# A change to a kernel

A Trainium2 kernel in raw Bass. Each change is traced through the code before it is run; then its result is given, and at the end why.

## The inputs

From the reference program:

~~~python
kernel_name = 'mk_gnn_preln_d1_gnn_r64_dbebd1'
_drawn_inputs = setup_inputs
def setup_inputs(seed: int=0):
    np.random.seed(seed)
    _w = jnp.asarray
    def _rec_inputs():
        import jax
        import jax.numpy as jnp
        _gk = jax.random.key(seed)
        x = -8.776e-05 + 1 * jax.random.normal(jax.random.fold_in(_gk, 1), (50000, 512), jnp.float32)
        src = jax.random.randint(jax.random.fold_in(_gk, 2), (12500,), 0, 50000, jnp.int32)
        dst = jnp.minimum((50000 * jax.random.uniform(jax.random.fold_in(_gk, 3), (12500,)) ** 2.0).astype(jnp.int32), 49999)
        _o = jnp.argsort(dst, stable=True)
        src = src[_o]
        dst = dst[_o]
        return (x, src, dst)
    x, src, dst = _rec_inputs()
    def _L0_gnn_setup():
        import jax, jax.numpy as jnp
        import numpy as np
        N_NODES = 10000
        N_EDGES = 2500
        D_FEAT = 512
        OUT_CH = 512
        key = jax.random.key(seed)
        k1, k2, k3, k4 = jax.random.split(key, 4)
        x = jax.random.normal(k1, (N_NODES, D_FEAT), dtype=jnp.float32)
        edge_index = jax.random.randint(k2, (N_EDGES, 2), 0, N_NODES, dtype=jnp.int64)
        W = jax.random.normal(k3, (OUT_CH, 2 * D_FEAT), dtype=jnp.float32) / np.sqrt(2 * D_FEAT)
        b = jax.random.normal(k4, (OUT_CH,), dtype=jnp.float32) * 0.01
        return {'x': x, 'edge_index': edge_index, 'num_local_nodes': N_NODES, 'W': W, 'b': b}
    _L0_gnn_all = _L0_gnn_setup()
    _L0_gnn_in = {k: v for k, v in _L0_gnn_all.items() if k in ('W', 'b')}
    del _L0_gnn_all
    return {'x': x, 'src': src, 'dst': dst, 'L0_gnn_W': _L0_gnn_in['W'], 'L0_gnn_b': _L0_gnn_in['b']}
def setup_inputs(seed=0):
    import zlib
    import numpy as np
    out = dict(_drawn_inputs(seed))
    spreads = {}
    factors = {'L0_gnn_b': 8.0}
    for name, (base, spread) in spreads.items():
        noise = np.random.default_rng([zlib.crc32(name.encode()), seed]).standard_normal(out[name].shape)
        drawn = base * np.exp(spread * noise) if base else spread * noise
        out[name] = jnp.asarray(drawn.astype(out[name].dtype))
    for name, factor in factors.items():
        out[name] = (out[name] * factor).astype(out[name].dtype)
    return out
~~~

## The kernel

This version passes the check below.

~~~python
import concourse.bass as bass
from concourse import mybir
from contextlib import ExitStack
def gnn_message_passing_kernel(
    nc: bass.Bass,
    x: bass.AP,
    node_cols: bass.AP,
    src_rows: bass.AP,
    w_chunks: bass.AP,
    bias: bass.AP,
    out: bass.AP,
):
    F32 = mybir.dt.float32
    F32R = mybir.dt.float32r
    I32 = mybir.dt.int32
    ALU = mybir.AluOpType
    ACT = mybir.ActivationFunctionType
    P = 128
    N, D = x.shape
    TILES = node_cols.shape[1] // 2
    OUT = bias.shape[1]
    SIDES = 2
    KD = D // P
    K = SIDES * KD
    EPS = 1e-5
    TRIPLES = 10
    FIRST3 = TILES - 2 - 3 * TRIPLES
    GROUPS = ([(f, 2) for f in range(0, FIRST3, 2)] + [(f, 3) for f in range(FIRST3, TILES - 2, 3)]
              + [(TILES - 2, 2)])
    W_LOADS = 4
    W_FIRST = 2
    XS = 8
    RAMP = 4
    RING = 52
    FIRST_ADD = 56
    ROWS = 4
    LANES = 32
    COPY_RUNS = 16
    COPY_ROWS = COPY_RUNS * 25
    COPIES = N // COPY_ROWS
    COPY_SLOTS = 5
    COPY_AHEAD = 3
    SMALL_ROUNDS = 2
    SMALL_PIECE = 5 * D * 4
    assert N % COPY_ROWS == 0 and COPIES % COPY_SLOTS == 0 and TILES % 8 == 2 and RING % 8 == 4 and OUT == D and D == 512
    assert FIRST_ADD <= RING + 4 <= TILES - 12 and FIRST3 >= RING + 12 and FIRST3 % 2 == 0 and TRIPLES % 2 == 0
    ctx = ExitStack()
    with ctx:
        def sb(name, shape, dt):
            return ctx.enter_context(nc.sbuf_tensor(name, shape, dt))
        def ps(name, shape):
            return ctx.enter_context(nc.psum_tensor(name, shape, F32))
        def sem(name):
            return ctx.enter_context(nc.semaphore(name))
        w_hi = sb("w_hi", [P, K, OUT], F32R)
        w_lo = sb("w_lo", [P, K, OUT], F32R)
        bias_bc = sb("bias_bc", [P, OUT], F32)
        node_i = sb("node_i", [P, 2 * TILES], I32)
        src_f = sb("src_f", [P, TILES], F32)
        spare_i = sb("spare_i", [P, 3], I32)
        spare_f = sb("spare_f", [P, 3], F32)
        to_spare = sb("to_spare", [P, TILES], F32)
        identity = sb("identity", [P, P], F32)
        earlier = sb("earlier", [P, 3 * P], F32)
        eps = sb("eps", [P, 1], F32)
        warm = sb("warm", [P, 1], F32)
        add_i = sb("add_i", [P, TILES], I32)
        xg = sb("xg", [P, XS, SIDES, D], F32)
        stats = sb("stats", [P, 2, SIDES, 6], F32)
        mean_var = sb("mean_var", [P, 2, SIDES, 2], F32)
        std = sb("std", [P, 2, SIDES], F32)
        rough = sb("rough", [P, 2, SIDES], F32)
        newton = sb("newton", [P, 2, 3, SIDES], F32)
        rstd = sb("rstd", [P, 2, SIDES], F32)
        neg_mean = sb("neg_mean", [P, 2, SIDES], F32)
        ht_hi = sb("ht_hi", [P, 2, SIDES, KD * P], F32R)
        ht_lo = sb("ht_lo", [P, 2, SIDES, KD * P], F32R)
        row_lanes = sb("row_lanes", [P, ROWS, 2 * P], I32)
        src_row = sb("src_row", [P, 3 * P], I32)
        same = sb("same", [P, 6, P], F32R)
        found = sb("found", [P, 3 * P], F32)
        count = sb("count", [P, 2], F32)
        move = sb("move", [P, 2], F32)
        zb = sb("zb", [P, OUT], F32)
        m_hi = sb("m_hi", [P, 3, OUT], F32R)
        m_lo = sb("m_lo", [P, 3, OUT], F32R)
        ring = sb("ring", [P, RING, OUT], F32)
        ht_ps = [[ps(f"ht_ps{b}{s}", [P, KD * P]) for s in range(SIDES)] for b in range(2)]
        z_ps = [ps(f"z_ps{b}", [P, OUT]) for b in range(2)]
        agg_ps = [ps(f"agg_ps{b}", [P, OUT]) for b in range(2)]
        nodes_loaded = sem("nodes_loaded")
        w_loaded = [sem(f"w_loaded{n}") for n in range(W_LOADS)]
        bias_loaded = sem("bias_loaded")
        copied = [sem(f"copied{j}") for j in range(COPY_SLOTS)]
        consts = sem("consts")
        eps_made = sem("eps_made")
        spare_made = sem("spare_made")
        x_arrived = [sem(f"x_arrived{b}") for b in range(XS)]
        first_arrived = [sem(f"first_arrived{s}") for s in range(SIDES)]
        first_mean = sem("first_mean")
        first_std = sem("first_std")
        first_rstd = sem("first_rstd")
        lanes_made = sem("lanes_made")
        row_arrived = [sem(f"row_arrived{b}") for b in range(ROWS)]
        row_spread = sem("row_spread")
        scattered = sem("scattered")
        src_cast = sem("src_cast")
        w_hi_ready = sem("w_hi_ready")
        w_lo_ready = sem("w_lo_ready")
        stats_done = sem("stats_done")
        var_ready = sem("var_ready")
        std_ready = sem("std_ready")
        rstd_done = sem("rstd_done")
        mean_ready = sem("mean_ready")
        centred = sem("centred")
        h_ready = sem("h_ready")
        transposed = sem("transposed")
        hi_ready = sem("hi_ready")
        lo_ready = sem("lo_ready")
        mm_done = sem("mm_done")
        biased = sem("biased")
        mhi_ready = sem("mhi_ready")
        mlo_ready = sem("mlo_ready")
        same_ready = sem("same_ready")
        counted = sem("counted")
        moved = sem("moved")
        add_ready = sem("add_ready")
        agg_done = sem("agg_done")
        ring_filled = sem("ring_filled")
        last_filled = sem("last_filled")
        def place(t, b):
            if not isinstance(t, int) or t < FIRST3:
                return b, t - b, 2
            if t >= TILES - 2:
                return 1 - b, t - b, 2
            pos = (t - FIRST3) % 3
            return pos, t - pos, 3
        def sums_before(t, b):
            pos, first, size = place(t, b)
            if isinstance(t, int) and first == 0:
                return 0
            last = place(first - 1, 1)[2] if isinstance(t, int) else 2
            return first - last + min(pos + 1, last)
        block = ctx.enter_context(nc.Block())
        @block.sync
        def _(sp):
            sp.dma_start(node_i[:, :], node_cols).then_inc(nodes_loaded, 16)
            w_of = w_chunks.rearrange("p (k o) -> p k o", o=OUT)
            for n in range(W_LOADS):
                if n == 2:
                    for side in range(SIDES):
                        sp.wait_ge(first_arrived[side], 16)
                ks = slice(n * K // W_LOADS, (n + 1) * K // W_LOADS)
                sp.dma_start(ring[:, ks, :], w_of[:, ks, :]).then_inc(w_loaded[n], 16)
            sp.dma_start(bias_bc[:, :], bias.to_broadcast([P, OUT])).then_inc(bias_loaded, 16)
            out_runs = out[0:N, :].rearrange("(c a b) d -> c a (b d)", a=COPY_RUNS, c=COPIES)
            x_runs = x.rearrange("(c a b) d -> c a (b d)", a=COPY_RUNS, c=COPIES)
            rounds = COPIES // COPY_SLOTS
            def copy(n, j, piece=None):
                if j >= COPY_AHEAD:
                    sp.wait_ge(copied[j - COPY_AHEAD], 16 * (n + 1))
                elif not (isinstance(n, int) and n == 0):
                    sp.wait_ge(copied[j - COPY_AHEAD + COPY_SLOTS], 16 * n)
                sp.dma_start(out_runs[COPY_SLOTS * n + j], x_runs[COPY_SLOTS * n + j], max_dma_last_dim=piece
                             ).then_inc(copied[j], 16)
            for n in range(SMALL_ROUNDS):
                for j in range(COPY_SLOTS):
                    copy(n, j, SMALL_PIECE)
            with sp.Fori(SMALL_ROUNDS, rounds) as n:
                for j in range(COPY_SLOTS):
                    copy(n, j)
            sp.wait_ge(scattered, 16 * TILES)
        @block.gpsimd
        def _(pool):
            def gather_side(t, s):
                b = t % XS
                if s == 0 and t >= RAMP:
                    pool.wait_ge(transposed, SIDES * (max(t - XS, (t - RAMP + 1) // 2) + 1))
                if t == 0 and s == 0:
                    pool.wait_ge(nodes_loaded, 16)
                column = s * TILES + t
                nc.gpsimd.indirect_dma_start(
                    out=xg[:, b, s, :], out_offset=None, in_=x,
                    in_offset=bass.IndirectOffsetOnAxis(ap=node_i[:, column:column + 1], axis=0),
                    bounds_check=last_node, oob_is_err=False
                ).then_inc(first_arrived[s] if t == 0 else x_arrived[b], 16)
            def add(group):
                first, size = GROUPS[group]
                if group == 0:
                    for j in range(COPY_SLOTS):
                        pool.wait_ge(copied[j], 16 * (COPIES // COPY_SLOTS))
                else:
                    pool.wait_ge(scattered, 16 * first)
                if group < len(GROUPS) - 1:
                    pool.wait_ge(add_ready, first + size)
                for t in range(first, first + size):
                    if group == len(GROUPS) - 1:
                        pool.wait_ge(add_ready, t + 1)
                    if t == TILES - 1:
                        pool.wait_ge(last_filled, 1)
                    else:
                        pool.wait_ge(ring_filled, t + 1)
                    nc.gpsimd.indirect_dma_start(
                        out=out, out_offset=bass.IndirectOffsetOnAxis(ap=add_i[:, t:t + 1], axis=0),
                        in_=ring[:, t % RING, :], in_offset=None, bounds_check=last_row,
                        compute_op=ALU.add).then_inc(scattered, 16)
            nc.gpsimd.memset(row_lanes[:, :, :], 0).then_inc(lanes_made, 1)
            last_node = pool.to_reg(N - 1)
            last_row = pool.to_reg(N + 3 * P - 1)
            nc.gpsimd.iota(spare_i[:, :], pattern=[[P, 3]], base=N, channel_multiplier=1).then_inc(spare_made, 1)
            nc.gpsimd.memset(eps[:, :], EPS).then_inc(eps_made, 1)
            nc.gpsimd.memset(identity[:, :], 0.0).then_inc(consts, 1)
            nc.gpsimd.memset(earlier[:, :], 1.0).then_inc(consts, 1)
            pool.wait_ge(consts, 2)
            nc.gpsimd.affine_select(out=identity[:, :], in_=identity[:, :], compare_op=ALU.not_equal, fill=1.0,
                                    base=0, pattern=[[-1, P]], channel_multiplier=1).then_inc(consts, 1)
            nc.gpsimd.affine_select(out=earlier[:, 2 * P:], in_=earlier[:, 2 * P:], compare_op=ALU.is_gt,
                                    fill=0.0, base=0, pattern=[[-1, P]], channel_multiplier=1
                                    ).then_inc(consts, 1)
            for t in range(FIRST_ADD):
                for s in range(SIDES):
                    gather_side(t, s)
            gathered = SIDES * FIRST_ADD
            for group, (first, size) in enumerate(GROUPS):
                add(group)
                if size == 3:
                    wanted = gathered + 3
                else:
                    wanted = SIDES * FIRST_ADD + 2 + min(group, 2) + group * 17 // 8
                while gathered < min(wanted, SIDES * TILES):
                    gather_side(gathered // SIDES, gathered % SIDES)
                    gathered += 1
        @block.vector
        def _(dve):
            def statistics(t, m):
                b = m % 2
                dve.wait_ge(x_arrived[m], 4 * (t - m) + (0 if m == 0 else 32))
                for s in range(SIDES):
                    nc.vector.bn_stats(stats[:, b, s, :], xg[:, m, s, :]).then_inc(stats_done, 1)
            def aggregate(t, b):
                if isinstance(t, int):
                    dve.wait_ge(stats_done, SIDES * (t + 1))
                for s in range(SIDES):
                    nc.vector.bn_aggr(mean_var[:, b, s, :], stats[:, b, s, :]).then_inc(var_ready, 1)
                dve.wait_ge(var_ready, SIDES * (t + 1))
                nc.vector.tensor_scalar(neg_mean[:, b, :], mean_var[:, b, :, 0], -1.0, None, ALU.mult
                                        ).then_inc(mean_ready, 1)
            def scales(t, b):
                dve.wait_ge(std_ready, t + 1)
                nc.vector.reciprocal(rough[:, b, :], std[:, b, :]).then_inc(rstd_done, 1)
                dve.wait_ge(rstd_done, 5 * t + 1)
                nc.vector.scalar_tensor_tensor(out=newton[:, b, 0, :], in0=mean_var[:, b, :, 1], scalar=EPS,
                                               in1=rough[:, b, :], op0=ALU.add, op1=ALU.mult
                                               ).then_inc(rstd_done, 1)
                dve.wait_ge(rstd_done, 5 * t + 2)
                nc.vector.tensor_tensor(newton[:, b, 1, :], newton[:, b, 0, :], rough[:, b, :], ALU.mult
                                        ).then_inc(rstd_done, 1)
                dve.wait_ge(rstd_done, 5 * t + 3)
                nc.vector.tensor_scalar(newton[:, b, 2, :], newton[:, b, 1, :], -0.5, 1.5, ALU.mult, ALU.add
                                        ).then_inc(rstd_done, 1)
                dve.wait_ge(rstd_done, 5 * t + 4)
                nc.vector.tensor_tensor(rstd[:, b, :], newton[:, b, 2, :], rough[:, b, :], ALU.mult
                                        ).then_inc(rstd_done, 1)
            def low_parts(t, b):
                for s in range(SIDES):
                    dve.wait_ge(hi_ready, SIDES * t + s + 1)
                    nc.vector.tensor_tensor(ht_lo[:, b, s, :], ht_ps[b][s][:, :], ht_hi[:, b, s, :].bitcast(F32),
                                            ALU.subtract).then_inc(lo_ready, 1)
            def add_bias(t, b):
                dve.wait_ge(mm_done, t + 1)
                if not isinstance(t, int):
                    dve.wait_ge(stats_done, SIDES * (t + 4))
                nc.vector.tensor_tensor(zb[:, :], z_ps[b][:, :], bias_bc[:, :], ALU.add).then_inc(biased, 1)
            def same_source(t, m):
                b = m % 2
                pos, first, size = place(t, b)
                if size == 3:
                    if b == 0 or pos == 0:
                        dve.wait_ge(row_arrived[m // 2], 2 * (t - m) + 16)
                    nc.vector.stream_shuffle(src_row[:, pos * P:(pos + 1) * P], row_lanes[:, m // 2, b * P:(b + 1) * P],
                                             [0] * LANES).then_inc(row_spread, 1)
                    dve.wait_ge(row_spread, t + 1)
                elif isinstance(t, int) and t == TILES - 2:
                    dve.wait_ge(row_arrived[m // 2], 2 * (t - m) + 16)
                    for half in range(2):
                        nc.vector.stream_shuffle(src_row[:, half * P:(half + 1) * P],
                                                 row_lanes[:, m // 2, (1 - half) * P:(2 - half) * P], [0] * LANES
                                                 ).then_inc(row_spread, 1)
                    dve.wait_ge(row_spread, t + 2)
                elif b == 0:
                    dve.wait_ge(row_arrived[m // 2], 2 * (t - m) + 16)
                    nc.vector.stream_shuffle(src_row[:, 0:2 * P], row_lanes[:, m // 2, :], [0] * LANES
                                             ).then_inc(row_spread, 2)
                    dve.wait_ge(row_spread, t + 2)
                if not (isinstance(t, int) and t < 2):
                    dve.wait_ge(agg_done, sums_before(t, b))
                width = (pos + 1) * P
                block = pos * (pos + 1) // 2
                row = src_row[:, 0:width]
                mine = src_f[:, bass.ds(t, 1)]
                nc.vector.tensor_scalar(same[:, block:block + pos + 1, :].rearrange("p a j -> p (a j)"), row, mine,
                                        None, ALU.is_equal).then_inc(same_ready, 1)
                nc.vector.scalar_tensor_tensor(out=found[:, 0:width], in0=row, scalar=mine,
                                               in1=earlier[:, 3 * P - width:], op0=ALU.is_equal, op1=ALU.mult,
                                               accum_out=count[:, b:b + 1]).then_inc(counted, 1)
            def lanes(t, b):
                dve.wait_ge(counted, t + 1)
                nc.vector.scalar_tensor_tensor(out=move[:, b:b + 1], in0=count[:, b:b + 1], scalar=0.5,
                                               in1=to_spare[:, bass.ds(t, 1)], op0=ALU.is_gt, op1=ALU.mult
                                               ).then_inc(moved, 1)
                dve.wait_ge(moved, t + 1)
                nc.vector.tensor_tensor(add_i[:, bass.ds(t, 1)], move[:, b:b + 1], src_f[:, bass.ds(t, 1)],
                                        ALU.add).then_inc(add_ready, 1)
            def message_low(t, b):
                pos = place(t, b)[0]
                dve.wait_ge(mhi_ready, t + 1)
                nc.vector.scalar_tensor_tensor(out=m_lo[:, pos, :], in0=zb[:, :], scalar=0.0,
                                               in1=m_hi[:, pos, :].bitcast(F32), op0=ALU.max, op1=ALU.subtract
                                               ).then_inc(mlo_ready, 1)
            def step(s, m):
                b = m % 2
                def has(d):
                    return not isinstance(s, int) or 0 <= s + d < TILES
                if has(2):
                    statistics(s + 2, (m + 2) % XS)
                if has(-1):
                    add_bias(s - 1, 1 - b)
                if has(2):
                    aggregate(s + 2, b)
                if has(-1):
                    same_source(s - 1, (m - 1) % XS)
                if isinstance(s, int) and s == 0:
                    low_parts(1, 1)
                if has(2):
                    scales(s + 2, b)
                if has(1) and not (isinstance(s, int) and s == 0):
                    low_parts(s + 1, 1 - b)
                if has(-1):
                    message_low(s - 1, 1 - b)
                    lanes(s - 1, 1 - b)
            dve.wait_ge(nodes_loaded, 16)
            dve.wait_ge(spare_made, 1)
            nc.vector.tensor_copy(src_f[:, :], node_i[:, 0:TILES]).then_inc(src_cast, 1)
            nc.vector.tensor_copy(spare_f[:, :], spare_i[:, :]).then_inc(src_cast, 1)
            dve.wait_ge(src_cast, 2)
            for b in range(2):
                nc.vector.scalar_tensor_tensor(out=to_spare[:, b:FIRST3:2], in0=src_f[:, b:FIRST3:2], scalar=-1.0,
                                               in1=spare_f[:, b:b + 1].to_broadcast([P, FIRST3 // 2]),
                                               op0=ALU.mult, op1=ALU.add).then_inc(src_cast, 1)
            for b in range(3):
                nc.vector.scalar_tensor_tensor(out=to_spare[:, FIRST3 + b:TILES - 2:3],
                                               in0=src_f[:, FIRST3 + b:TILES - 2:3], scalar=-1.0,
                                               in1=spare_f[:, b:b + 1].to_broadcast([P, TRIPLES]),
                                               op0=ALU.mult, op1=ALU.add).then_inc(src_cast, 1)
            nc.vector.scalar_tensor_tensor(out=to_spare[:, TILES - 2:], in0=src_f[:, TILES - 2:], scalar=-1.0,
                                           in1=spare_f[:, 0:2], op0=ALU.mult, op1=ALU.add).then_inc(src_cast, 1)
            def w_low_parts(first, end):
                for k in range(first, end):
                    dve.wait_ge(w_hi_ready, k + 1)
                    nc.vector.tensor_tensor(w_lo[:, k, :], ring[:, k, :], w_hi[:, k, :].bitcast(F32),
                                            ALU.subtract).then_inc(w_lo_ready, 1)
            def first_moments(s, mean_sem):
                dve.wait_ge(first_arrived[s], 16)
                nc.vector.bn_stats(stats[:, 0, s, :], xg[:, 0, s, :]).then_inc(stats_done, 1)
                dve.wait_ge(stats_done, s + 1)
                nc.vector.bn_aggr(mean_var[:, 0, s, :], stats[:, 0, s, :]).then_inc(var_ready, 1)
                dve.wait_ge(var_ready, s + 1)
                nc.vector.tensor_scalar(neg_mean[:, 0, s:s + 1], mean_var[:, 0, s, 0:1], -1.0, None, ALU.mult
                                        ).then_inc(mean_sem, 1)
            def first_scale(s, std_sem, rstd_sem):
                near = rough[:, 0, s:s + 1]
                dve.wait_ge(std_sem, 1)
                nc.vector.reciprocal(near, std[:, 0, s:s + 1]).then_inc(rstd_sem, 1)
                dve.wait_ge(rstd_sem, 1)
                nc.vector.scalar_tensor_tensor(out=newton[:, 0, 0, s:s + 1], in0=mean_var[:, 0, s, 1:2], scalar=EPS,
                                               in1=near, op0=ALU.add, op1=ALU.mult).then_inc(rstd_sem, 1)
                dve.wait_ge(rstd_sem, 2)
                nc.vector.tensor_tensor(newton[:, 0, 1, s:s + 1], newton[:, 0, 0, s:s + 1], near, ALU.mult
                                        ).then_inc(rstd_sem, 1)
                dve.wait_ge(rstd_sem, 3)
                nc.vector.tensor_scalar(newton[:, 0, 2, s:s + 1], newton[:, 0, 1, s:s + 1], -0.5, 1.5, ALU.mult,
                                        ALU.add).then_inc(rstd_sem, 1)
                dve.wait_ge(rstd_sem, 4)
                nc.vector.tensor_tensor(rstd[:, 0, s:s + 1], newton[:, 0, 2, s:s + 1], near, ALU.mult
                                        ).then_inc(rstd_sem, 1)
            def first_low_part(s):
                dve.wait_ge(hi_ready, s + 1)
                nc.vector.tensor_tensor(ht_lo[:, 0, s, :], ht_ps[0][s][:, :], ht_hi[:, 0, s, :].bitcast(F32),
                                        ALU.subtract).then_inc(lo_ready, 1)
            w_low_parts(0, W_FIRST)
            first_moments(0, first_mean)
            first_scale(0, first_std, first_rstd)
            first_moments(1, mean_ready)
            first_scale(1, std_ready, rstd_done)
            first_low_part(0)
            w_low_parts(W_FIRST, KD)
            first_low_part(1)
            statistics(1, 1)
            aggregate(1, 1)
            w_low_parts(KD, K)
            scales(1, 1)
            dve.wait_ge(bias_loaded, 16)
            dve.wait_ge(consts, 4)
            dve.wait_ge(src_cast, 8)
            for s in range(0, 3):
                step(s, s)
            rounds = (FIRST3 - 2) // XS
            with dve.Fori(3, 3 + XS * (rounds - 1) + 1, XS) as s:
                for d in range(XS):
                    step(s + d, (3 + d) % XS)
            for s in range(3 + XS * rounds, TILES + 1):
                step(s, s % XS)
            dve.wait_ge(agg_done, TILES)
            nc.vector.tensor_copy(ring[:, (TILES - 1) % RING, :], agg_ps[0][:, :]).then_inc(last_filled, 1)
        @block.scalar
        def _(act):
            def load_row(t, slot):
                act.dma_start(row_lanes[0::LANES, slot, :],
                              src_rows[0:1, bass.ds(t * P, 2 * P)].to_broadcast([P // LANES, 2 * P])
                              ).then_inc(row_arrived[slot], 16)
            def w_high_parts(first, end):
                for k in range(first, end):
                    if k % (K // W_LOADS) == 0:
                        act.wait_ge(w_loaded[k // (K // W_LOADS)], 16)
                    nc.scalar.copy(w_hi[:, k, :], ring[:, k, :]).then_inc(w_hi_ready, 1)
            def high_parts(t, b):
                for s in range(SIDES):
                    act.wait_ge(transposed, SIDES * t + s + 1)
                    if s == 0 and not (isinstance(t, int) and t < 2):
                        act.wait_ge(mm_done, t - 1)
                    nc.scalar.copy(ht_hi[:, b, s, :], ht_ps[b][s][:, :]).then_inc(hi_ready, 1)
            def centre(t, m):
                b = m % 2
                act.wait_ge(mean_ready, t + 1)
                for s in range(SIDES):
                    nc.scalar.activation(xg[:, m, s, :], xg[:, m, s, :], ACT.Relu, bias=neg_mean[:, b, s:s + 1]
                                         ).then_inc(centred, 1)
            def divide(t, m):
                b = m % 2
                act.wait_ge(rstd_done, 5 * (t + 1))
                for s in range(SIDES):
                    act.wait_ge(centred, SIDES * t + s + 1)
                    nc.scalar.activation(xg[:, m, s, :], xg[:, m, s, :], ACT.Copy, scale=rstd[:, b, s:s + 1]
                                         ).then_inc(h_ready, 1)
            def deviation(t, b):
                act.wait_ge(var_ready, SIDES * (t + 1))
                nc.scalar.activation(std[:, b, :], mean_var[:, b, :, 1], ACT.Sqrt, bias=eps[:, :]
                                     ).then_inc(std_ready, 1)
            def message_high(t, b):
                act.wait_ge(biased, t + 1)
                if not (isinstance(t, int) and t < 2):
                    act.wait_ge(agg_done, sums_before(t, b))
                nc.scalar.activation(m_hi[:, place(t, b)[0], :], zb[:, :], ACT.Relu).then_inc(mhi_ready, 1)
            def store_sum(t, bank, again):
                act.wait_ge(agg_done, t + 1)
                slot = t - RING if again else t
                nc.scalar.copy(ring[:, bass.ds(slot, 1), :].rearrange("p a o -> p (a o)"), agg_ps[bank][:, :]
                               ).then_inc(ring_filled, 1)
            def store_pair(t, again):
                if again:
                    act.wait_ge(scattered, 16 * (t - RING) + 32)
                for b in range(2):
                    store_sum(t + b, b, again)
            def step(s, m, again=False):
                b = m % 2
                def has(d):
                    return not isinstance(s, int) or 0 <= s + d < TILES
                triple = isinstance(s, int) and FIRST3 <= s - 4 < TILES - 2 and (s - 4 - FIRST3) % 3 == 0
                if triple:
                    act.wait_ge(scattered, 16 * (s - 1 - RING))
                    store_sum(s - 4, 0, True)
                    store_sum(s - 3, 1, True)
                    if s == TILES - 1:
                        store_sum(s - 2, 0, True)
                if has(1):
                    high_parts(s + 1, 1 - b)
                if has(-1):
                    message_high(s - 1, 1 - b)
                if has(2):
                    deviation(s + 2, b)
                    centre(s + 2, (m + 2) % XS)
                if triple and s < TILES - 1:
                    store_sum(s - 2, 0, True)
                if b and has(-3) and place(s - 3, 0)[2] == 2:
                    store_pair(s - 3, again)
                if b and has(-3) and has(2 * ROWS - 2):
                    act.wait_ge(counted, s - 1)
                    load_row(s + 2 * ROWS - 3, (m - 3) % XS // 2)
                if has(2):
                    divide(s + 2, (m + 2) % XS)
            act.wait_ge(lanes_made, 1)
            for pair in range(ROWS):
                load_row(2 * pair, pair)
            act.wait_ge(eps_made, 1)
            nc.scalar.activation(warm[:, :], eps[:, :], ACT.Sqrt)
            w_high_parts(0, W_FIRST)
            def first_centre(s, mean_sem, std_sem):
                act.wait_ge(var_ready, s + 1)
                nc.scalar.activation(std[:, 0, s:s + 1], mean_var[:, 0, s, 1:2], ACT.Sqrt, bias=eps[:, :]
                                     ).then_inc(std_sem, 1)
                act.wait_ge(mean_sem, 1)
                nc.scalar.activation(xg[:, 0, s, :], xg[:, 0, s, :], ACT.Relu, bias=neg_mean[:, 0, s:s + 1]
                                     ).then_inc(centred, 1)
            def first_divide(s, rstd_sem):
                act.wait_ge(rstd_sem, 5)
                act.wait_ge(centred, s + 1)
                nc.scalar.activation(xg[:, 0, s, :], xg[:, 0, s, :], ACT.Copy, scale=rstd[:, 0, s:s + 1]
                                     ).then_inc(h_ready, 1)
            def first_high_part(s):
                act.wait_ge(transposed, s + 1)
                nc.scalar.copy(ht_hi[:, 0, s, :], ht_ps[0][s][:, :]).then_inc(hi_ready, 1)
            first_centre(0, first_mean, first_std)
            first_divide(0, first_rstd)
            first_centre(1, mean_ready, std_ready)
            first_high_part(0)
            first_divide(1, rstd_done)
            w_high_parts(W_FIRST, KD)
            first_high_part(1)
            w_high_parts(KD, K)
            deviation(1, 1)
            centre(1, 1)
            divide(1, 1)
            for s in range(0, 3):
                step(s, s)
            with act.Fori(3, RING - XS, XS) as s:
                for d in range(XS):
                    step(s + d, (3 + d) % XS)
            for s in range(RING - 1, RING + 3):
                step(s, s % XS)
            rounds = (FIRST3 - RING - 2) // XS
            with act.Fori(RING + 3, RING + 3 + XS * (rounds - 1) + 1, XS) as s:
                for d in range(XS):
                    step(s + d, (RING + 3 + d) % XS, again=True)
            for s in range(RING + 3 + XS * rounds, TILES):
                step(s, s % XS, again=True)
            act.wait_ge(scattered, 16 * (TILES - RING))
            store_sum(TILES - 2, 1, True)
            step(TILES, TILES % XS, again=True)
        @block.tensor
        def _(pe):
            def transposes(t, m):
                b = m % 2
                for s in range(SIDES):
                    pe.wait_ge(h_ready, SIDES * t + s + 1)
                    if not (isinstance(t, int) and t < 2):
                        pe.wait_ge(lo_ready, SIDES * (t - 2) + s + 1)
                    for k in range(KD):
                        last = nc.tensor.transpose(ht_ps[b][s][:, k * P:(k + 1) * P],
                                                   xg[:, m, s, k * P:(k + 1) * P], identity[:, :])
                    last.then_inc(transposed, 1)
            def products(t, b, sides=(0, 1)):
                if not (isinstance(t, int) and t < 2):
                    pe.wait_ge(biased, t - 1)
                for s in sides:
                    pe.wait_ge(lo_ready, SIDES * t + s + 1)
                    for k in range(KD):
                        if isinstance(t, int) and t == 0:
                            pe.wait_ge(w_lo_ready, s * KD + k + 1)
                        hi = ht_hi[:, b, s, k * P:(k + 1) * P]
                        lo = ht_lo[:, b, s, k * P:(k + 1) * P]
                        c = s * KD + k
                        nc.tensor.matmul(z_ps[b][:, :], hi, w_hi[:, c, :], start=(c == 0), stop=False)
                        nc.tensor.matmul(z_ps[b][:, :], hi, w_lo[:, c, :], start=False, stop=False)
                        last = nc.tensor.matmul(z_ps[b][:, :], lo, w_hi[:, c, :], start=False, stop=(c == K - 1))
                if sides[-1] == 1:
                    last.then_inc(mm_done, 1)
            def sum_of(bank, terms):
                for n, (blk, pos) in enumerate(terms):
                    nc.tensor.matmul(agg_ps[bank][:, :], same[:, blk, :], m_hi[:, pos, :], start=(n == 0), stop=False)
                    last = nc.tensor.matmul(agg_ps[bank][:, :], same[:, blk, :], m_lo[:, pos, :], start=False,
                                            stop=(n == len(terms) - 1))
                last.then_inc(agg_done, 1)
            def sums_of_pair(t):
                pe.wait_ge(same_ready, t + 2)
                if not isinstance(t, int) or t >= 2:
                    pe.wait_ge(ring_filled, t)
                pe.wait_ge(mlo_ready, t + 2)
                sum_of(0, ((0, 0), (1, 1)))
                sum_of(1, ((2, 1),))
            def first_sums_of_triple(t):
                pe.wait_ge(same_ready, t + 3)
                pe.wait_ge(ring_filled, t)
                pe.wait_ge(mlo_ready, t + 3)
                sum_of(0, ((0, 0), (1, 1), (3, 2)))
                sum_of(1, ((2, 1), (4, 2)))
            def last_sum_of_triple(t):
                pe.wait_ge(ring_filled, t + 1)
                sum_of(0, ((5, 2),))
            def first_of_last_pair(t):
                pe.wait_ge(same_ready, t + 1)
                pe.wait_ge(ring_filled, t)
                pe.wait_ge(mlo_ready, t + 1)
                sum_of(1, ((2, 1),))
                nc.tensor.matmul(agg_ps[0][:, :], same[:, 1, :], m_hi[:, 1, :], start=True, stop=False)
                nc.tensor.matmul(agg_ps[0][:, :], same[:, 1, :], m_lo[:, 1, :], start=False, stop=False)
            def second_of_last_pair(t):
                pe.wait_ge(same_ready, t + 1)
                pe.wait_ge(mhi_ready, t + 1)
                nc.tensor.matmul(agg_ps[0][:, :], same[:, 0, :], m_hi[:, 0, :], start=False, stop=False)
                pe.wait_ge(mlo_ready, t + 1)
                nc.tensor.matmul(agg_ps[0][:, :], same[:, 0, :], m_lo[:, 0, :], start=False, stop=True
                                 ).then_inc(agg_done, 1)
            def step(s, m, pair=None, triple=None, rest=None):
                b = m % 2
                def has(d):
                    return not isinstance(s, int) or 0 <= s + d < TILES
                if has(1):
                    transposes(s + 1, (m + 1) % XS)
                if rest:
                    last_sum_of_triple(s - 4)
                if has(0):
                    products(s, b)
                if pair:
                    sums_of_pair(s - 2)
                if triple:
                    first_sums_of_triple(s - 3)
            pe.wait_ge(consts, 4)
            transposes(0, 0)
            products(0, 0)
            transposes(1, 1)
            products(1, 1, (0,))
            transposes(2, 2)
            products(1, 1, (1,))
            step(2, 2, pair=True)
            rounds = (FIRST3 - 2) // XS
            with pe.Fori(3, 3 + XS * (rounds - 1) + 1, XS) as s:
                for d in range(XS):
                    step(s + d, (3 + d) % XS, pair=d % 2 == 1)
            for s in range(3 + XS * rounds, TILES - 1):
                in_triples = FIRST3 < s
                step(s, s % XS, pair=s % 2 == 0 and s <= FIRST3,
                     triple=in_triples and s > FIRST3 + 2 and (s - FIRST3) % 3 == 0,
                     rest=in_triples and s > FIRST3 + 3 and (s - FIRST3) % 3 == 1)
            last_sum_of_triple(TILES - 5)
            products(TILES - 1, 1, (0,))
            first_of_last_pair(TILES - 2)
            products(TILES - 1, 1, (1,))
            second_of_last_pair(TILES - 1)
def kernel(x, src, dst, L0_gnn_W, L0_gnn_b):
    import numpy as np
    import concourse.bacc as bacc
    from concourse import mybir as mb
    from concourse.bass_utils import run_bass_kernel_spmd
    x, src, dst, w, b = (np.asarray(a) for a in (x, src, dst, L0_gnn_W, L0_gnn_b))
    n, d = x.shape
    edges = src.shape[0]
    tiles = -(-edges // 128)
    pad = tiles * 128 - edges
    src_pad = np.concatenate([src, np.full(pad, n, src.dtype)]).reshape(tiles, 128)
    dst_pad = np.concatenate([dst, np.full(pad, 0, dst.dtype)]).reshape(tiles, 128)
    arrays = {
        "x": np.ascontiguousarray(x),
        "node_cols": np.ascontiguousarray(np.concatenate([src_pad.T, dst_pad.T], axis=1)),
        "src_rows": np.ascontiguousarray(src_pad.reshape(1, -1)),
        "w_chunks": np.ascontiguousarray(w.T.reshape(-1, 128, w.shape[0]).transpose(1, 0, 2).reshape(128, -1)),
        "bias": np.ascontiguousarray(b.reshape(1, -1)),
    }
    nc = bacc.Bacc("TRN2", target_bir_lowering=False, num_devices=1, dynamic_dma_scratch_size=8192)
    args = [nc.dram_tensor(name, a.shape, mb.dt.from_np(a.dtype), kind="ExternalInput").ap()
            for name, a in arrays.items()]
    out = nc.dram_tensor("out", (n + 384, d), mb.dt.float32, kind="ExternalOutput").ap()
    gnn_message_passing_kernel(nc, *args, out)
    result = run_bass_kernel_spmd(nc, [arrays], core_ids=[0])
    return result.results[0]["out"][:n]
~~~

## The check

Each version is built for the chip and then run in the instruction-level simulator with its race detector on. The run must end, and the outputs must be finite and agree with the reference within bounds. A version can fail by a data race, a semaphore race, a deadlock, NaN or inf, wrong values, a read of memory that it has not written, or a refusal by the build. The simulator fills memory that was never written with NaN and refuses most reads of bytes that still belong to an earlier tile.

## Change 1, to the kernel above

~~~diff
--- before.py
+++ after.py
@@ -268,8 +268,6 @@
                                             ALU.subtract).then_inc(lo_ready, 1)
             def add_bias(t, b):
                 dve.wait_ge(mm_done, t + 1)
-                if not isinstance(t, int):
-                    dve.wait_ge(stats_done, SIDES * (t + 4))
                 nc.vector.tensor_tensor(zb[:, :], z_ps[b][:, :], bias_bc[:, :], ALU.add).then_inc(biased, 1)
             def same_source(t, m):
                 b = m % 2
@@ -321,11 +319,10 @@
                 b = m % 2
                 def has(d):
                     return not isinstance(s, int) or 0 <= s + d < TILES
-                if has(2):
-                    statistics(s + 2, (m + 2) % XS)
                 if has(-1):
                     add_bias(s - 1, 1 - b)
                 if has(2):
+                    statistics(s + 2, (m + 2) % XS)
                     aggregate(s + 2, b)
                 if has(-1):
                     same_source(s - 1, (m - 1) % XS)
~~~

### Trace

1. Hunks, in order.
 - Hunk 1, `add_bias`: the lines `if not isinstance(t, int): dve.wait_ge(stats_done, SIDES * (t + 4))` go. They touch semaphore `stats_done`; the add that follows touches `z_ps`, `bias_bc`, `zb` and `biased`.
 - Hunk 2, `step` of the vector engine: `statistics(s + 2, ...)` moves from before `add_bias(s - 1, ...)` to just before `aggregate(s + 2, b)`. It touches `xg`, `stats`, `x_arrived` and `stats_done`.

2. Sizes: 12500 edges give TILES = 98, so FIRST3 = 98 - 2 - 30 = 66 and GROUPS has triples from 66. On the vector engine `rounds = (66 - 2) // 8 = 8`, so steps 0 to 2 run with an int `s`, steps 3 to 66 run inside `dve.Fori` with a register `s`, and steps 67 to 98 are int again.

3. Could the earlier `add_bias` deadlock? At step s it waits `mm_done >= s`, which is products(s-1). These need `lo_ready` for tile s-1, made by `low_parts` in step s-2 (step 0 for tile 1, and the first parts for tile 0), and `biased >= s-2`, made in earlier steps. None of it needs statistics(s+2). The gather of tile s+2 waits on `transposed`, not on the statistics of that tile. No cycle forms.

4. Is `zb` still safe? add_bias(s-1) overwrites `zb`, which message_low(s-2) and message_high(s-2) read. message_low first waits `mhi_ready >= t + 1`, so the scalar read of tile s-2 has completed before step s. The vector read is an earlier instruction of the same queue. `lanes` follows it with waits on `counted` and `moved`, and the `moved` wait, on an instruction issued after that read, covers it. `z_ps` is guarded by `mm_done` as before, and products(t) by `biased`. These places close.

5. Is the write of `stats` safe against older reads? Slot `b` for tile s+2 was last read by `bn_aggr` of tile s, whose completion was waited by `var_ready >= SIDES * (t + 1)` in step s-2. That line closes the write-after-read. `x_arrived[m]` still stands in front of the `xg` read.

6. Is the read of `stats` by `bn_aggr` ordered behind `bn_stats`? In `aggregate` the wait is `if isinstance(t, int): dve.wait_ge(stats_done, SIDES * (t + 1))`. By hand:
 - Step 0, tile 2, int: wait `stats_done >= 6`. Tile 0 gave 2, tile 1 gave 2, tile 2 gives 2, so it covers both sides.
 - Step 3, tile 5, register: no wait in `aggregate`. Before the change, statistics(5) raised `stats_done` to 12, and add_bias(2) waited for `SIDES * (2 + 4)` = 12. That was exactly tile 5's two increments, so the removed wait was the one that ordered `bn_aggr` in the loop.
 - Step 34, tile 36: the same, old wait 2 * (33 + 4) = 74 = 2 * 37. Now there is none.
 - Step 67, tile 69, int: wait `stats_done >= 140`, present.

7. Does anything else stand between them in the new loop body? The sequence is `wait x_arrived`, `bn_stats` side 0, `bn_stats` side 1, `bn_aggr` side 0, `bn_aggr` side 1, then `wait var_ready`. No wait of any kind falls after a `bn_stats` and before the `bn_aggr` that reads its output. The later `var_ready` wait only comes after the reads. `add_bias`, which earlier separated the two, now runs ahead of both.

8. Does queue order on the vector engine suffice? The Trainium skill, on VectorE, says that its drain does not make a same-engine read-after-write safe and that a semaphore is needed. It also reports that one intervening op removed the stale read in measurement. Here one op does lie between each pair: side 1's `bn_stats` for side 0, and side 0's `bn_aggr` for side 1. That is a measured remedy for values on silicon, not an ordering edge by semaphore. Everywhere else this kernel puts a wait on such a pair: `first_moments` waits `stats_done`, `scales` waits `rstd_done` four times, `lanes` waits `counted` and `moved`. With the race detector on, the write of `stats[:, b, s, :]` and the read by `bn_aggr` are unordered in loop steps 3 to 66.

9. Remaining places: `stats_done` has no other waiter in the loop, and its increments still come from one engine in order, so the int waits after the loop count correctly. No operand, shape or buffer changed, so the build has nothing new to refuse.

10. Weighing: one fault stands, an unsynchronised read-after-write on `stats` between `bn_stats` and `bn_aggr` in loop steps 3 to 66, first at tile 5. It holds on every schedule as a missing edge. The forecast is a data race report; the remaining doubt is whether the detector accepts same-queue order with an instruction in between.

Verdict before the run: it fails with a data race (chance of passing: 8 in 100).

### Result

The version failed with a data race.

~~~text
RaceCondition: Single-core race (core 0)
READ(stats) without proper synchronization with prior op WRITE(stats) which is DVE instruction #95, but this READ is only synchronized with DVE instructions through #92.
Prior Instruction I-916 : DVE BNStats wait:S[x_arrived5]>=R[DVE_tmp_913] out=[dt.float32@stats_set+12:[[24, 128], [1, 6]]] in=[dt.float32@xg_set+5120:[[8192, 128], [1, 512]]]  update:S[stats_done]++1
Current Instruction I-918 : DVE BNStatsAggregate out=[dt.float32@mean_var_set+4:[[8, 128], [1, 2]]] in=[dt.float32@stats_set+12:[[24, 128], [1, 6]]]  update:S[var_ready]++1
~~~

## Trying a fix

Steps 6 to 8 found this: I-916 is the `bn_stats` of slot 1, side 0 (`stats` offset +12, `x_arrived5`, tile 5), and I-918 its `bn_aggr`. Write #95 lies past the synchronised #92. `aggregate` must wait on `stats_done` for register `t` too.

~~~diff
--- before.py
+++ after.py
@@ -239,6 +239,5 @@
                     nc.vector.bn_stats(stats[:, b, s, :], xg[:, m, s, :]).then_inc(stats_done, 1)
             def aggregate(t, b):
-                if isinstance(t, int):
-                    dve.wait_ge(stats_done, SIDES * (t + 1))
+                dve.wait_ge(stats_done, SIDES * (t + 1))
                 for s in range(SIDES):
                     nc.vector.bn_aggr(mean_var[:, b, s, :], stats[:, b, s, :]).then_inc(var_ready, 1)
~~~

For tile 5 the wait is `stats_done >= 12`, exactly both of its increments after five earlier tiles, so each `bn_aggr` follows its writes in every loop step. Both `bn_stats` stand ahead of the wait in the queue, so no deadlock arises. `zb` reuse stays covered by `mhi_ready` and the `moved` wait in `lanes`. The remaining risk is another edge that the removed wait in `add_bias` supplied; none appears in the code, which makes a pass likely. Chance of passing: 94 in 100.

The patched version passed the check.

The run confirms that the pair is ordered in every step that the check ran; the patched version was not run on a chip. The patch cures the fault: the wait counts exactly the two `bn_stats` increments of each tile up to the one about to be aggregated. Both parts of the change stay, and `add_bias` still waits on `mm_done` alone. Only issuing `bn_aggr` without a wait is given up. The code shows no other place to mend.

## Why change 1 failed

The deciding rule, from the Trainium skill on VectorE, is that the drain after an instruction does not by itself make a same-engine read-after-write safe; a semaphore wait between the two does. Before the change, `dve.wait_ge(stats_done, SIDES * (t + 4))` in `add_bias` gave the loop that wait, standing between `statistics` and `aggregate`.

Harm on a chip is unclear: the skill page measured that one intervening DVE op removes such a stale read, and by the code one lies between each pair here. The failing version was not run on a chip.

The trace in hindsight. Step 6 decided it: the integer-only wait in `aggregate`, and the removed wait's 12 matched against tile 5's increments. Steps 7 and 8 hold as well.

The failing run settles step 10's doubt: for a write and a later read on the vector engine, the detector does not accept queue order with one instruction in between. It does not settle step 8's question of stale values on silicon. The patched version passed, so the check found no second fault behind the first.

To carry over. When a wait is deleted from one helper, or a producer is moved past it, check whether another helper's read on the same engine relied on its count, especially where that helper's own wait is skipped for a register index.
